# A change to a kernel

A Trainium2 kernel in raw Bass. Each change is traced through the code before it is run; then its result is given, and at the end why.

## The inputs

From the reference program:

~~~python
kernel_name = 'mk_seq_postln_d1_jaxref_r4_1a40e1'
_drawn_inputs = setup_inputs
def setup_inputs(seed: int=0):
    np.random.seed(seed)
    _w = jnp.asarray
    def _L0_attn_setup():
        import jax, jax.numpy as jnp
        import numpy as np
        import math
        B, N, E, D = (4, 2048, 256, 64)
        key = jax.random.key(seed)
        kx, kq, kk, kv, ko = jax.random.split(key, 5)
        x = jax.random.normal(kx, (B, N, E), dtype=jnp.float32)
        wq = jnp.sign(jax.random.normal(kq, (D, E), dtype=jnp.float32)) / math.sqrt(E)
        wk = jnp.sign(jax.random.normal(kk, (D, E), dtype=jnp.float32)) / math.sqrt(E)
        wv = jnp.sign(jax.random.normal(kv, (D, E), dtype=jnp.float32)) / math.sqrt(E)
        wo = jnp.sign(jax.random.normal(ko, (E, D), dtype=jnp.float32)) / math.sqrt(D)
        return {'x': x, 'wq': wq, 'wk': wk, 'wv': wv, 'wo': wo}
    _L0_attn_in = _L0_attn_setup()
    def _L0_ffn_setup():
        import jax, jax.numpy as jnp
        import numpy as np
        D_IN, D_HID = (256, 1024)
        def _ternary(key, shape):
            return jax.random.randint(key, shape, -1, 2).astype(jnp.float32)
        def _tlin(x, w, s):
            return jnp.einsum('bsi,oi->bso', x, w) * s
        key = jax.random.key(seed)
        ks = jax.random.split(key, 12)
        inv = lambda fan: 1.0 / np.sqrt(fan).astype(np.float32)
        return {'x': jax.random.normal(ks[0], (4, 512, D_IN), dtype=jnp.float32), 'w1_w': _ternary(ks[1], (D_HID, D_IN)), 'w1_s': jax.random.uniform(ks[2], (D_HID,), dtype=jnp.float32) * inv(D_IN), 'w2_w': _ternary(ks[3], (D_HID, D_IN)), 'w2_s': jax.random.uniform(ks[4], (D_HID,), dtype=jnp.float32) * inv(D_IN), 'h1_w': _ternary(ks[5], (D_HID, D_HID)), 'h1_s': jax.random.uniform(ks[6], (D_HID,), dtype=jnp.float32) * inv(D_HID), 'h2_w': _ternary(ks[7], (D_HID, D_HID)), 'h2_s': jax.random.uniform(ks[8], (D_HID,), dtype=jnp.float32) * inv(D_HID), 'w3_w': _ternary(ks[9], (D_IN, D_HID)), 'w3_s': jax.random.uniform(ks[10], (D_IN,), dtype=jnp.float32) * inv(D_HID)}
    _L0_ffn_in = _L0_ffn_setup()
    _d = {'L0_attn_x': _L0_attn_in['x'], 'L0_attn_wq': _L0_attn_in['wq'], 'L0_attn_wk': _L0_attn_in['wk'], 'L0_attn_wv': _L0_attn_in['wv'], 'L0_attn_wo': _L0_attn_in['wo'], 'L0_ffn_w1_w': _L0_ffn_in['w1_w'], 'L0_ffn_w1_s': _L0_ffn_in['w1_s'], 'L0_ffn_w2_w': _L0_ffn_in['w2_w'], 'L0_ffn_w2_s': _L0_ffn_in['w2_s'], 'L0_ffn_h1_w': _L0_ffn_in['h1_w'], 'L0_ffn_h1_s': _L0_ffn_in['h1_s'], 'L0_ffn_h2_w': _L0_ffn_in['h2_w'], 'L0_ffn_h2_s': _L0_ffn_in['h2_s'], 'L0_ffn_w3_w': _L0_ffn_in['w3_w'], 'L0_ffn_w3_s': _L0_ffn_in['w3_s']}
    _x0 = _d['L0_attn_x']
    _d['L0_attn_x'] = jax.random.normal(jax.random.fold_in(jax.random.key(seed), 1), (1, 4096, 256), dtype=_x0.dtype)
    del _x0
    return _d
def setup_inputs(seed=0):
    import zlib
    import numpy as np
    out = dict(_drawn_inputs(seed))
    spreads = {}
    factors = {'L0_ffn_w1_w': 8.0,
     'L0_ffn_w1_s': 8.0,
     'L0_ffn_w2_w': 8.0,
     'L0_ffn_w2_s': 8.0,
     'L0_ffn_h1_w': 8.0,
     'L0_ffn_h1_s': 8.0,
     'L0_ffn_h2_w': 8.0,
     'L0_ffn_h2_s': 8.0,
     'L0_ffn_w3_w': 8.0,
     'L0_ffn_w3_s': 8.0}
    for name, (base, spread) in spreads.items():
        noise = np.random.default_rng([zlib.crc32(name.encode()), seed]).standard_normal(out[name].shape)
        drawn = base * np.exp(spread * noise) if base else spread * noise
        out[name] = jnp.asarray(drawn.astype(out[name].dtype))
    for name, factor in factors.items():
        out[name] = (out[name] * factor).astype(out[name].dtype)
    return out
~~~

## The kernel

This version passes the check below. Parts that the changes do not touch are left out, as marked.

~~~python
import math
import concourse.bass as bass
from concourse import mybir
from contextlib import ExitStack
P = 128
TOK, E, D, HID = 4096, 256, 64, 1024
BLK = 512
NB = TOK // BLK
NP = NB // 2
TPB = BLK // P
EC = E // P
HC = HID // P
HALF = HID // 2
KH = HC // 2
EPS = 1e-5
CTX_SCALE = math.sqrt(3.0 / D)
NCST = 3
WCH = 1024
W1_AT, W2_AT = 0, EC * HID
NPROD = 7
USES = 18
# ... lines 22 to 29 stand in the diff
    return sum(2 if kind == "sums" else 1 for kind, _ in BIT_ORDER[:upto])
# ... lines 31 to 37 stand in the diff
def homes(p, l):
    a, b, c, d, e, f = quarters(p)
    return (a, b, c, d, e, f) if l == 0 else (f, e, b, a, c, d)
def slot_of(p, u):
    return (u - 2 if p == NP - 1 and u >= 16 else u) % SLOTS
def operand_home(p, u):
    if u < 2 * NPROD:
        x11, x21, x12, x22, t2, _ = homes(p, u // NPROD)
        return (x11, x21, t2, x11, x21, x12, x22)[u % NPROD]
    x11, x21, _, _, t2, c11 = homes(p, 1)
    return (c11, t2, x11, x21)[u - 2 * NPROD]
def build(nc, xT_in, xr_in, wkv_src, wq_in, wo_in, w1_in, w2_in, h1_in, h2_in, w3_src, sc_in, s3_in, out):
    f32, f32r, i32, u16 = mybir.dt.float32, mybir.dt.float32r, mybir.dt.int32, mybir.dt.uint16
    ALU, ACT, AX = mybir.AluOpType, mybir.ActivationFunctionType, mybir.AxisListType
    ctx = ExitStack()
    with ctx:
        def sem(name):
            return ctx.enter_context(nc.semaphore(name))
# ... lines 56 to 58 left out
        def sb(name, shape, dt=f32):
            at = top[0]
            top[0] = at + -(-math.prod(shape[1:]) * width[dt] // 32) * 32
            assert top[0] <= nc.sbuf_usable_end
            return nc.alloc_sbuf_tensor_at(name, shape, dt, offset=at)
        def over(name, at, shape, dt=f32):
            return nc.alloc_sbuf_tensor_at(name, shape, dt, offset=at)
        w12 = sb("w12", [P, 2 * EC * HID], f32r)
        w3_at = top[0]
        w3 = sb("w3", [P, HC, E], f32r)
        ring = sb("ring", [P, SLOTS, KH, HALF], f32r)
        q_at = top[0]
# ... lines 71 to 73 left out
        r_at = top[0]
        R = [sb(f"R{i}", [P, 2, KH, BLK], f32r) for i in range(SLOTS)]
        xr = sb("xr", [P, 4, TPB * E])
        x1T_at = top[0]
        x1T = [sb(f"x1T{i}", [P, 2, EC, BLK], f32r) for i in range(2)]
        qs_at = top[0]
        qs = [sb(f"qs{i}", [P, BLK], f32r) for i in range(2)]
        sg_at = top[0]
# ... lines 82 to 88 stand in the diff
        ones = sb("ones", [P, 1])
        nhalf = sb("nhalf", [P, TPB])
        eps = sb("eps", [P, TPB])
        nones = sb("nones", [P, TPB])
        shift = sb("shift", [P, 2, TPB])
        st = [sb(f"st{i}", [P, 2, TPB, 6]) for i in range(2)]
        mv = [sb(f"mv{i}", [P, 2, TPB, 2]) for i in range(2)]
# ... lines 96 to 110 stand in the diff
        unit = [over(f"unit{i}", unit_at[i], [P, 4, HALF]) for i in range(NU)]
        beside = [over(f"beside{i}", beside_at[i], [P, HALF]) for i in range(NU)]
        scaled = U[:, 1, 2:4, :].rearrange("p a n -> p (a n)").rearrange("p (t e) -> p t e", e=E)
        ps = ctx.enter_context(nc.psum_tensor("ps", [P, 8, BLK], f32))
        A, B = 0, 4
        w12_dram = nc.dram_tensor("w12_dram", (P, 2 * EC * HID), f32, kind="Internal").ap()
        q_dram = nc.dram_tensor("q_dram", (P, NB - 4, BLK), f32, kind="Internal").ap()
        w3_dram = nc.dram_tensor("w3_dram", (P, HC * E), f32, kind="Internal").ap()
        combos = nc.dram_tensor("combos", (P, 2, NPROD, KH, HALF), f32, kind="Internal").ap()
        combo_of = (5, 6, 0, 4, 3, 1, 2)
# ... lines 121 to 126 stand in the diff
        w3_relayed, w3_in = sem("w3_relayed"), sem("w3_in")
        unit_in = [sem(f"unit_in{i}") for i in range(NU)]
        unit_out = [sem(f"unit_out{i}") for i in range(NU)]
# ... lines 130 to 132 left out
        combo_step, combos_made, bits_done = sem("combo_step"), sem("combos_made"), sem("bits_done")
        flagsum, fsum_done, flag_done = sem("flagsum"), sem("fsum_done"), sem("flag_done")
        kv_ready, kv_out = sem("kv_ready"), sem("kv_out")
        et_ready, et_out = sem("et_ready"), sem("et_out")
        t1_ready, t1_hi, t1_lo = sem("t1_ready"), sem("t1_hi"), sem("t1_lo")
        q_ready, qhi_done, qlo_done = sem("q_ready"), sem("qhi_done"), sem("qlo_done")
        op_tile, op_ready, tr_ready = sem("op_tile"), sem("op_ready"), sem("tr_ready")
# ... lines 140 to 154 left out
        tile_sum = [sem(f"tile_sum{i}") for i in range(2)]
# ... lines 156 to 179 left out
        def rows_bank(b):
            if b < NB - 2:
                return A + 2 * (b % 2)
            return B + 2 * (b % 2)
        def rows_of(b):
            at = rows_bank(b)
# ... lines 186 to 196 stand in the diff
            sources = (h1_in, h2_in)
            def load_xT(f):
                sp.dma_start(xT[f][:, :], xT_in[:, f * TPB * E:(f + 1) * TPB * E]).then_inc(xT_here[f], 16)
            def store_q(b):
                sp.wait_ge(q_raw, b - 1)
                sp.dma_start(q_dram[:, b - 4, :], q_stage[b - 4][:, :]).then_inc(q_stored, 16)
            def load_q(b):
                sp.wait_ge(q_stored, 16 * (NB - 4))
                sp.dma_start(xr[:, b % 4, 0:BLK], q_dram[:, b - 4, :]).then_inc(xf_in[b % 4], 16)
            def load_rows(b):
                sp.dma_start(xr[:, b % 4, :], xr_in[:, b * TPB * E:(b + 1) * TPB * E]).then_inc(xf_in[b % 4], 16)
            def relay_w12(i):
                at = i * EC * HID
                sp.dma_start(w12_dram[:, at:at + EC * HID], (w1_in, w2_in)[i]).then_inc(w12_relayed[i], 16)
            def load_w12(i):
                at = i * EC * HID
                sp.wait_ge(w12_relayed[i], 16)
                sp.dma_start(w12[:, at:at + EC * HID].bitcast(f32), w12_dram[:, at:at + EC * HID]).then_inc(w12_in[i], 16)
# ... lines 215 to 223 left out
            def store_unit(i):
                sp.wait_ge(combos_made, i + 1)
                sp.dma_start(combos[:, i // KH, 0:4, i % KH, :], unit[i][:, :, :]).then_inc(unit_out[i], 16)
                sp.dma_start(combos[:, i // KH, 4, i % KH, :], beside[i][:, :]).then_inc(unit_out[i], 16)
            def load_ring(g):
                L, n = g // NPROD, g % NPROD
                if g >= SLOTS:
                    sp.wait_ge(prod, n_prod((g - SLOTS) // NPROD, (g - SLOTS) % NPROD, KH - 1))
                if L < 2 and n == 0:
                    sp.wait_ge(hidden_relayed[L], 32)
                if L < 2 and n == 2:
                    for i in range(L * KH, (L + 1) * KH):
                        sp.wait_ge(unit_out[i], UNIT_STORED)
                sp.dma_start(ring[:, g % SLOTS, :, :].bitcast(f32), combos[:, L % 2, combo_of[n], :, :]).then_inc(ring_in[g % SLOTS], 16)
            def store_block(b):
                if b == NB - 2:
                    sp.wait_ge(tail_norm, TPB)
                else:
                    sp.wait_ge(norm_done[1], b + 1)
                sp.dma_start(out[:, b * TPB * E:(b + 1) * TPB * E], xr[:, b % 4, :]).then_inc(stored[b % 2], 16)
# ... lines 244 to 250 stand in the diff
                sp.dma_start(dst, src).then_inc(cst_in, 16)
            relay_w12(0)
# ... lines 253 to 315 left out
            for q in range(TPB):
                sp.wait_ge(*((tile_norm[1], q + 1) if q < TPB - 1 else (last_norm[1], 1)))
                at = (NB - 1) * TPB * E + q * E
                sp.dma_start(out[:, at:at + E], xr[:, 3, q * E:(q + 1) * E]).then_inc(stored[1], 16)
            sp.wait_ge(stored[0], NP * 16)
            sp.wait_ge(stored[1], (NP - 1 + TPB) * 16)
        @block.gpsimd
        def _(pool):
# ... lines 324 to 329 left out
            nc.gpsimd.memset(eps[:, :], EPS).then_inc(made, 1)
            nc.gpsimd.memset(nones[:, :], -1.0).then_inc(made, 1)
# ... lines 332 to 338 stand in the diff
                    pool.wait_ge(op_ready, 1)
                if i >= 6:
                    pool.wait_ge(h_made, 2 * HC)
                nc.gpsimd.tensor_tensor(beside[i][:, :], w11, w21, ALU.subtract).then_inc(combo_step, 1)
                pool.wait_ge(combo_step, 3 * i + 1)
# ... lines 344 to 354 stand in the diff
                nc.gpsimd.tensor_tensor(ve[ln][:, k, :], mv[ln][:, k, :, 1], eps[:, :], ALU.add).then_inc(ve_done[ln], 1)
                pool.wait_ge(ve_done[ln], n)
                nc.gpsimd.tensor_tensor(rstd[ln][:, k, :], ve[ln][:, k, :], nhalf[:, :], ALU.pow).then_inc(rstd_done[ln], 1)
            def lo_of_last(c):
# ... lines 359 to 361 left out
                nc.gpsimd.tensor_tensor(r[:, 1, c, :], quarter[operand_home(p, u)][:, c, :], r[:, 0, c, :].bitcast(f32),
                                        ALU.subtract).then_inc(lo_tail, 1)
            def shift_of_block():
# ... lines 365 to 367 left out
                pool.wait_ge(rstd_done[1], NB - 1)
# ... lines 369 to 373 left out
            def inverse_deviation_tilewise(ln):
                for q in range(TPB):
                    pool.wait_ge(tile_aggr[ln], q + 1)
                    nc.gpsimd.tensor_tensor(ve[ln][:, ln, q:q + 1], mv[ln][:, ln, q, 1:2], eps[:, 0:1], ALU.add).then_inc(tile_ve[ln], 1)
                    pool.wait_ge(tile_ve[ln], q + 1)
                    nc.gpsimd.tensor_tensor(rstd[ln][:, ln, q:q + 1], ve[ln][:, ln, q:q + 1], nhalf[:, 0:1], ALU.pow).then_inc(tile_rstd[ln], 1)
                    if q < ACT_TILES[ln]:
                        shift_of_tile(ln, q)
# ... lines 382 to 386 left out
            def differences(p, l):
                L = 2 * p + l
                x11, _, x12, x22, t2 = (quarter[i] for i in homes(p, l)[:5])
                for c in range(KH):
# ... lines 391 to 399 left out
                    else:
                        pool.wait_ge(unit_out[0], UNIT_STORED)
                        pool.wait_ge(bits_done, n_bits("sums", 0))
                    nc.gpsimd.tensor_tensor(t2[:, c, :], x22[:, c, :], x12[:, c, :], ALU.subtract).then_inc(t_done, 1)
            def further_differences(p, l):
                L, u0 = 2 * p + l, NPROD * l
                x11, x21, _, _, t2 = (quarter[i] for i in homes(p, l)[:5])
                for c in range(KH):
                    pool.wait_ge(lo_done, n_split(p, u0, c))
                    pool.wait_ge(t_done, n_t(L, 2 * c + 1))
                    nc.gpsimd.tensor_tensor(x11[:, c, :], t2[:, c, :], x11[:, c, :], ALU.subtract).then_inc(t_done, 1)
                for c in range(KH):
# ... lines 412 to 420 stand in the diff
            combine(3)
            for p in range(NP):
# ... lines 423 to 443 left out
        def _(act):
            taken = [0]
            def bits(src, s, col):
                if taken[0]:
                    act.wait_ge(bits_done, taken[0])
                taken[0] += 1
# ... lines 450 to 455 stand in the diff
            def bits_of_whole(i):
                act.wait_ge(unit_in[i], 16)
                bits(unit[i][:, 0:3:2, :].bitcast(u16).rearrange("p a (n two) -> p a n two", two=2)[:, :, :, 0], 1 + i // KH, 3 * (i % KH))
            def bits_of_sums(i, parts=range(2)):
                act.wait_ge(combos_made, i + 1)
                if 0 in parts:
                    bits(low_halves(unit[i][:, :, :].rearrange("p a n -> p (a n)")), 1 + i // KH, 3 * (i % KH) + 1)
                if 1 in parts:
                    bits(low_halves(beside[i][:, :]), 1 + i // KH, 3 * (i % KH) + 2)
# ... lines 465 to 467 left out
            def raw_q(b):
                act.wait_ge(q_ready, b + 1)
                nc.scalar.copy(xr[:, b, 0:BLK] if b < 4 else q_stage[b - 4][:, :], ps[:, Q_BANK[b], :]).then_inc(q_raw, 1)
# ... lines 471 to 517 left out
            def hi(p, u, c):
# ... lines 519 to 523 left out
                elif u < NPROD:
                    beta, at = {0: (2 * p, 0), 1: (2 * p, KH), 6: (2 * p + 1, KH)}[n]
# ... lines 526 to 572 left out
            def hidden(p, l):
# ... lines 574 to 619 left out
                for j in range(KH):
                    gelu(p, l, 3, j)
                    if l == 0:
                        hi(p, u0 + 8, j)
# ... lines 624 to 672 stand in the diff
                if p < NP - 1:
                    beta = 2 * p + 2
                    for j in range(HC):
                        silu(beta, j, B)
# ... lines 677 to 690 left out
        def _(dve):
            def flag_out(s):
                dve.wait_ge(flagsum, s + 1)
                nc.vector.tensor_reduce(fsum[:, s:s + 1], flag_at(s), AX.X, ALU.max).then_inc(fsum_done, 1)
                dve.wait_ge(fsum_done, s + 1)
                nc.vector.tensor_scalar(flag[:, s:s + 1], fsum[:, s:s + 1], 0.0, None, ALU.is_gt).then_inc(flag_done, 1)
            def lo_of_q(b):
                lower = slice(D, 2 * D)
# ... lines 699 to 704 stand in the diff
                    nc.vector.tensor_tensor(x1T[b % 2][:, 1, c, :], ps[:, bank + c, :], x1T[b % 2][:, 0, c, :].bitcast(f32),
                                            ALU.subtract).then_inc(trlo_done, 1)
            def residual1(b, bank):
                dve.wait_ge(op_ready, b)
                dve.wait_ge(xf_in[b % 4], xf_rows(b))
                nc.vector.tensor_tensor(xr[:, b % 4, :], ps[:, bank:bank + 2, :].rearrange("p a n -> p (a n)"),
# ... lines 711 to 721 left out
            def stats(ln, b, n, tiles=range(TPB)):
# ... lines 723 to 729 left out
                for q in tiles:
                    last = nc.vector.bn_stats(st[ln][:, b % 2, q, :], y[:, q, :])
# ... lines 732 to 735 left out
                for q in range(TPB):
                    last = nc.vector.bn_aggr(mv[ln][:, b % 2, q, :], st[ln][:, b % 2, q, :])
                last.then_inc(aggr_done[ln], 1)
            def normalise(ln, b, n):
                y = xr[:, b % 4, :].rearrange("p (t e) -> p t e", e=E)
                dve.wait_ge(rstd_done[ln], n)
                for q in range(TPB):
                    last = nc.vector.tensor_scalar(y[:, q, :], y[:, q, :], mv[ln][:, b % 2, q, 0:1], rstd[ln][:, b % 2, q:q + 1],
# ... lines 744 to 769 left out
            def hidden(p, l):
# ... lines 771 to 801 left out
                for j in range(KH + 1):
                    if j < KH:
                        add_fourth(L, j)
                    if L == 0 and j == 1:
                        residual1(a, B)
                    if L == 0 and j == KH - 1:
                        residual1(b, B + 2)
                    if j > 0:
                        lo(p, u0 + 7, j - 1)
                if l == 0 and p > 0 and more:
# ... lines 812 to 820 stand in the diff
                if l == 1 and not more:
                    residual2(NB - 2)
# ... lines 823 to 835 left out
            for f in range(NB):
                dve.wait_ge(kv_ready, f + 1)
# ... lines 838 to 849 stand in the diff
            def normalised_tilewise(ln, b, add):
                y = xr[:, b % 4, :].rearrange("p (t e) -> p t e", e=E)
                for q in range(TPB):
                    add(q, y[:, q, :]).then_inc(tile_sum[ln], 1)
                    dve.wait_ge(tile_sum[ln], q + 1)
# ... lines 855 to 857 left out
                for q in range(ACT_TILES[ln], TPB):
                    dve.wait_ge(tile_rstd[ln], q + 1)
                    nc.vector.tensor_scalar(y[:, q, :], y[:, q, :], mv[ln][:, ln, q, 0:1], rstd[ln][:, ln, q:q + 1],
                                            ALU.subtract, ALU.mult).then_inc(last_norm[ln], 1)
            def attention_residual(q, y):
                dve.wait_ge(op_tile, q + 1)
                return nc.vector.tensor_tensor(y, ps[:, q, 0:E], y, ALU.add)
            def down_residual(q, y):
                dve.wait_ge(w3b, NP - 1 + q + 1)
                nc.vector.tensor_tensor(scaled[:, q, :], tail_rows(q), s3b[:, :], ALU.mult).then_inc(tile_scaled, 1)
                dve.wait_ge(tile_scaled, q + 1)
# ... lines 869 to 874 stand in the diff
            for j in range(HC):
                gate(0, 0, j, A)
# ... lines 877 to 884 left out
            for j in range(HC):
                if j == KH:
                    dve.wait_ge(q_stored, 16 * (NB - 4))
                gate(0, 1, j, A)
                if j == 0:
                    lo(0, 0, KH - 1)
# ... lines 891 to 897 stand in the diff
                if p < NP - 1:
                    beta = 2 * p + 2
                    for j in range(HC):
                        gate(p + 1, beta, j, B)
# ... lines 902 to 911 left out
                    for c in range(KH):
                        lo(p + 1, 1, c)
# ... lines 914 to 931 stand in the diff
                    pe.wait_ge(x_first, 16)
                else:
                    pe.wait_ge(xT_here[f], 16)
                if f >= 2:
                    pe.wait_ge(kv_out, f - 1)
                xt = xT[f].rearrange("p (t c n) -> p t c n", c=EC, t=TPB)
                for q in range(TPB):
                    if f == 0 and q == 1:
                        pe.wait_ge(xT_here[0], 16)
                    for c in range(EC):
                        last = nc.tensor.matmul(ps[:, f % 2, q * P:(q + 1) * P], xt[:, q, c, :], wkv[:, c, :],
                                                start=c == 0, stop=c == EC - 1)
                last.then_inc(kv_ready, 1)
            def energy(f):
                pe.wait_ge(kv_out, f + 1)
                for q in range(TPB):
                    k, v = kv[f % 2][:, q * P:q * P + D], kv[f % 2][:, q * P + D:(q + 1) * P]
                    last = nc.tensor.matmul(ps[0:D, 2, 0:D], v, k, start=(f == 0 and q == 0),
                                            stop=(f == NB - 1 and q == TPB - 1))
                last.then_inc(et_ready, 1)
# ... lines 952 to 954 left out
            def attention_tile(b, q, to):
                for part in range(2):
                    if b == 0 and q == 0:
                        pe.wait_ge((t1_hi, t1_lo)[part], 1)
                    last = nc.tensor.matmul(to, qs[b % 2][:, q * P:(q + 1) * P], T1s[:, part, :], start=part == 0, stop=part == 1)
                return last
            def attention_out(b, to):
                pe.wait_ge(qlo_done, b + 1)
                for q in range(TPB):
                    last = attention_tile(b, q, to(q))
                last.then_inc(op_ready, 1)
            def transposed_tile(b, q, bank):
                y = xr[:, b % 4, :].rearrange("p (t e) -> p t e", e=E)
                for c in range(EC):
                    last = nc.tensor.transpose(ps[:, bank + c, q * P:(q + 1) * P], y[:, q, c * P:(c + 1) * P], ident[:, :])
                return last
            def transposes(b, bank):
                pe.wait_ge(norm_done[0], b)
                for q in range(TPB):
# ... lines 974 to 983 stand in the diff
            def exact(ap):
                return ap
            def plain(ap):
                return ap.bitcast(f32)
            def stages_from(s, stages):
                if s == len(stages):
                    return
                load_flag(s)
                with pe.If(inexact[s] == 0):
                    stages[s](exact)
                    stages_from(s + 1, stages)
                with pe.Else():
                    for n in range(s, len(stages)):
                        pe.wait_ge(flag_done, n + 1)
                        stages[n](plain)
# ... lines 999 to 1009 left out
            def l1(beta, base, view, side=None):
                for t in range(2 * HC):
                    j, at = t // 2, (W1_AT, W2_AT)[t % 2]
# ... lines 1013 to 1015 left out
                    for n in range(2 * EC):
                        c, part = (n % EC, n // EC) if t == 0 else (n // 2, n % 2)
# ... lines 1018 to 1020 left out
                        last = nc.tensor.matmul(ps[:, base + t % 4, :], w, view(x1T[beta % 2][:, part, c, :]),
# ... lines 1022 to 1025 left out
            def bank_free(p, l, n, j):
# ... lines 1027 to 1047 left out
                elif n == 5:
                    pe.wait_ge(add_done, n_add(L, 0, j))
                    if p < NP - 1 and l == 1 and j == 0:
                        pe.wait_ge(trlo_done, EC * (2 * p + 4))
                else:
                    pe.wait_ge(add_done, n_add(L, 1, j))
            def product(p, l, n, view):
                L, u = 2 * p + l, NPROD * l + n
                g = NPROD * L + n
                bank = B if n in (0, 2, 3, 4) else A
# ... lines 1058 to 1064 stand in the diff
                    for k in range(KH):
                        if j == 0:
                            pe.wait_ge(lo_done, n_split(p, u, k))
                        w = view(ring[:, g % SLOTS, k, j * P:(j + 1) * P])
                        for part in range(2):
                            last = nc.tensor.matmul(ps[:, bank + j, :], w, view(R[slot_of(p, u)][:, part, k, :]),
                                                    start=n in (0, 1, 5) and k == 0 and part == 0,
                                                    stop=n in (1, 4, 6) and k == KH - 1 and part == 1, skip_group_check=True)
                    last.then_inc(prod, 1)
            def hidden(p, l, view):
                L = 2 * p + l
                more = p < NP - 1
                a, b = 2 * p + 2, 2 * p + 3
                for n in range(4):
                    product(p, l, n, view)
                if more and l == 1:
                    for i in range(2):
                        pe.wait_ge(add_done, n_add(L, 0, 2 * i + 1))
                        transposes(a + i, A + 2 * i)
                product(p, l, 4, view)
                product(p, l, 5, view)
                if l == 0 and more:
                    for i in range(2):
                        pe.wait_ge(gelu_done, n_gelu(L, 1, 2 * i + 1))
# ... lines 1089 to 1095 stand in the diff
                product(p, l, 6, view)
            def w3_half(b, half, view):
                p, u = b // 2, 14 + 2 * (b % 2) + half
                at = {14: 0, 15: KH, 16: KH, 17: 0}[u]
# ... lines 1100 to 1107 left out
                for k in range(KH):
                    pe.wait_ge(lo_done, n_split(p, u, k))
                    w = view(w3[:, at + k, :])
                    for q in range(TPB):
                        for part in range(2):
                            last = nc.tensor.matmul(rows_of(b)[:, q, :], view(slot[:, part, k, q * P:(q + 1) * P]), w,
# ... lines 1114 to 1121 left out
            def w3_last(view):
                p, L = NP - 1, 2 * NP - 1
                def tile(u, q):
                    first = u == 16
                    slot, at = R[slot_of(p, u)], KH if first else 0
                    if first:
                        pe.wait_ge(*((gelu_done, n_gelu(L, 1, 2 + q)) if q < 2 else (add_done, n_add(L, 2, q - 2))))
                    for k in range(KH):
                        if q == 0:
                            pe.wait_ge(*((lo_tail, k + 1) if first else (lo_done, n_split(p, 16, k))))
                        for part in range(2):
                            last = nc.tensor.matmul(tail_rows(q), view(slot[:, part, k, q * P:(q + 1) * P]), view(w3[:, at + k, :]),
                                                    start=first and k == 0 and part == 0, stop=not first and k == KH - 1 and part == 1,
                                                    skip_group_check=True)
                    if not first:
                        last.then_inc(w3b, 1)
                for u, q in ((16, 0), (16, 1), (16, 2), (17, 0), (16, 3), (17, 1), (17, 2), (17, 3)):
                    tile(u, q)
            pe.wait_ge(zeros_made, 1)
# ... lines 1141 to 1167 stand in the diff
            def attention_half(h):
                pe.wait_ge(qlo_done, 2)
                pe.wait_ge(q_raw, 4 + h)
# ... lines 1171 to 1190 stand in the diff
                        transposes(1, 6)
# ... lines 1192 to 1202 stand in the diff
                        hidden(p, 0, view)
                        hidden(p, 1, view)
                    if p < NP - 1:
                        l1(2 * p + 2, B, view)
                        w3_half(2 * p, 0, view)
                        w3_half(2 * p, 1, view)
                        w3_half(2 * p + 1, 0, view)
                        l1(2 * p + 3, B, view)
# ... lines 1211 to 1217 stand in the diff
def kernel(**inputs):
    import numpy as np
# ... lines 1220 to 1245 left out
~~~

## The check

Each version is built for the chip and then run in the instruction-level simulator with its race detector on. The run must end, and the outputs must be finite and agree with the reference within bounds. A version can fail by a data race, a semaphore race, a deadlock, NaN or inf, wrong values, a read of memory that it has not written, or a refusal by the build. The simulator fills memory that was never written with NaN and refuses most reads of bytes that still belong to an earlier tile.

## Change 1, to the kernel above

~~~diff
--- before.py
+++ after.py
@@ -22,8 +22,8 @@
 SLOTS = 3
 NU = 2 * KH
 BITS = 3 * KH
-BIT_ORDER = [("whole", 0), *[("w12", i) for i in range(4)], ("whole", 1), ("sums", 0), ("sums", 1),
-             ("whole", 2), ("whole", 3), ("sums", 2), ("sums", 3), ("whole", 4), ("whole", 5), ("sums", 4),
+BIT_ORDER = [("wq", 0), ("whole", 0), *[("w12", i) for i in range(4)], ("whole", 1), ("whole", 2), ("sums", 0), ("whole", 3),
+             ("sums", 1), ("sums", 2), ("sums", 3), ("whole", 4), ("whole", 5), ("sums", 4),
              ("whole", 6), ("whole", 7), ("sums", 5), ("sums", 6), ("sums", 7), ("w3", 0), ("w3", 1)]
 def n_bits(what, i):
     upto = BIT_ORDER.index((what, i)) + 1
@@ -31,7 +31,8 @@
 WARM_START = 7
 TR1_AFTER = 4
 ACT_TILES = (2, 3)
-Q_BETWEEN = 5
+Q_BETWEEN = 4
+FLAGS = 5
 Q_BANK = (4, 5, 6, 7, 5, 4, 5, 3)
 def quarters(p):
     return (0, 1, 2, 3, 4, 5) if p % 2 == 0 else (1, 0, 3, 2, 5, 4)
@@ -82,7 +83,6 @@
         sg = sb("sg", [P, 2, BLK])
         junk = sb("junk", [P, 2 * WCH], mybir.dt.uint8)
         T1s = sb("T1s", [2 * D, 2, E], f32r)
-        wq = sb("wq", [P, EC, 2 * D])
         s3b = sb("s3b", [P, E])
         sc = sb("sc", [P, 4, HC])
         ident = sb("ident", [P, P])
@@ -96,15 +96,19 @@
         ve = [sb(f"ve{i}", [P, 2, TPB]) for i in range(2)]
         rstd = [sb(f"rstd{i}", [P, 2, TPB]) for i in range(2)]
         lowf = sb("lowf", [P, 4, BITS])
-        fsum = sb("fsum", [1, 4])
-        flag = sb("flag", [1, 4], i32)
+        fsum = sb("fsum", [1, FLAGS])
+        flag = sb("flag", [1, FLAGS], i32)
         kv = [over(f"kv{i}", q_at + 2048 * i, [P, BLK]) for i in range(2)]
         wkv = over("wkv", q_at + 4096, [P, EC, 2 * D])
         wo = over("wo", q_at + 5120, [D, E])
         ET = over("ET", q_at + 6144, [D, 2, D])
         zeros = over("zeros", q_at + 8192, [P, BLK], mybir.dt.bfloat16)
         q_stage = [over(f"q_stage{i}", q_at + 3 * 8192 + 2048 * i, [P, BLK]) for i in range(NB - 4)]
+        wq = over("wq", q_at + 2 * 8192, [P, EC, 2 * D])
+        wqr = over("wqr", q_at + 2 * 8192 + 1024, [P, EC, 2 * D], f32r)
         xT = [over(f"xT{f}", r_at + 4096 * f, [P, TPB * E]) for f in range(NB)]
+        xhi = [over(f"xhi{i}", x1T_at + 4096 * i, [P, EC, BLK], f32r) for i in range(4)]
+        xlo = [over(f"xlo{f}", r_at + 4096 * f, [P, TPB * E], f32r) for f in range(NB)]
         t2_at, c11_at = q_at + 4 * 8192, q_at + 5 * 8192
         unit_at = (t2_at, r_at + 2 * 16384, r_at + 2 * 16384 + 8192, u_at, u_at + 8192, w3_at, x1T_at, x1T_at + 8192)
         beside_at = (c11_at, c11_at + 2048, c11_at + 4096, c11_at + 6144, qs_at, qs_at + 2048, sg_at + 2048, sg_at)
@@ -121,6 +125,7 @@
         wkv_in, wq_here, cst_in, x_first = sem("wkv_in"), sem("wq_in"), sem("cst_in"), sem("x_first")
         xT_here = [sem(f"xT_in{f}") for f in range(NB)]
         q_raw, q_stored = sem("q_raw"), sem("q_stored")
+        wq_rounded, xhi_done, xlo_done = sem("wq_rounded"), sem("xhi_done"), sem("xlo_done")
         xf_in = [sem(f"xf_in{i}") for i in range(4)]
         w12_relayed = [sem(f"w12_relayed{i}") for i in range(2)]
         w12_in = [sem(f"w12_in{i}") for i in range(2)]
@@ -186,11 +191,13 @@
             return ps[:, at:at + 2, :].rearrange("p a n -> p (a n)").rearrange("p (t e) -> p t e", e=E)
         def tail_rows(q):
             return ps[:, (B + 2, B + 3, A, A + 1)[q], 0:E]
+        def tiles_of(x):
+            return x.rearrange("p (t c n) -> p c t n", c=EC, t=TPB)
         def low_halves(ap):
             return ap.bitcast(u16).rearrange("p (n two) -> p n two", two=2)[:, :, 0]
         def flag_at(s):
-            bank = (A + 3, B + 3, B + 3, B)[s]
-            return ps[0:1, bank, 0:(4 * BITS if s == 3 else BITS)]
+            bank = (A + 3, A, B + 3, B + 3, B)[s]
+            return ps[0:1, bank, 0:(1, BITS, BITS, BITS, 4 * BITS)[s]]
         block = ctx.enter_context(nc.Block())
         @block.sync
         def _(sp):
@@ -244,7 +251,6 @@
             sp.dma_start(xT[0][:, 0:E], xT_in[:, 0:E]).then_inc(x_first, 16)
             sp.dma_start(xT[0][:, E:TPB * E], xT_in[:, E:TPB * E]).then_inc(xT_here[0], 16)
             load_xT(1)
-            sp.dma_start(wq[:, :, :], wq_in).then_inc(wq_here, 16)
             for f in range(2, NB):
                 load_xT(f)
             for dst, src in ((wo[:, :], wo_in), (sc[:, :, :], sc_in), (s3b[:, :], s3_in.partition_broadcast(P))):
@@ -332,7 +338,7 @@
             nc.gpsimd.memset(lowf[:, :, :], 0.0).then_inc(made, 1)
             pool.wait_ge(made, 7)
             def combine(i):
-                w11, w21, _, w22 = (unit[i][:, a, :] for a in range(4))
+                w11, w21, w12_, w22 = (unit[i][:, a, :] for a in range(4))
                 pool.wait_ge(unit_in[i], 16)
                 pool.wait_ge(bits_done, n_bits("whole", i))
                 if i in (4, 5):
@@ -344,11 +350,8 @@
                 nc.gpsimd.tensor_tensor(w21, w21, w22, ALU.add).then_inc(combo_step, 1)
                 pool.wait_ge(combo_step, 3 * i + 2)
                 nc.gpsimd.tensor_tensor(w11, w21, w11, ALU.subtract).then_inc(combo_step, 1)
-                if i != 1:
-                    last_sum(i)
-            def last_sum(i):
                 pool.wait_ge(combo_step, 3 * i + 3)
-                nc.gpsimd.tensor_tensor(unit[i][:, 2, :], unit[i][:, 2, :], unit[i][:, 0, :], ALU.subtract).then_inc(combos_made, 1)
+                nc.gpsimd.tensor_tensor(w12_, w12_, w11, ALU.subtract).then_inc(combos_made, 1)
             def inverse_deviation(ln, n):
                 k = (n - ln) % 2
                 pool.wait_ge(aggr_done[ln], n)
@@ -412,9 +415,8 @@
                     pool.wait_ge(lo_done, n_split(p, u0 + 1, c))
                     nc.gpsimd.tensor_tensor(x21[:, c, :], x21[:, c, :], t2[:, c, :], ALU.subtract).then_inc(t_done, 1)
             combine(0)
+            inverse_deviation_tilewise(0)
             combine(1)
-            inverse_deviation_tilewise(0)
-            last_sum(1)
             inverse_deviation(0, 1)
             pool.wait_ge(norm_done[0], 1)
             combine(2)
@@ -450,6 +452,15 @@
                 n = math.prod(src.shape[1:])
                 dst = junk[:, 0:n] if len(src.shape) == 2 else junk[:, 0:n].rearrange("p (a n) -> p a n", a=src.shape[1])
                 nc.scalar.activation(dst, src, ACT.Copy, accum_out=lowf[:, s, col:col + 1]).then_inc(bits_done, 1)
+            def bits_of_wq():
+                bits(low_halves(wq[:, :, :].rearrange("p c n -> p (c n)")), 0, BITS - 1)
+            def high_x(f):
+                act.wait_ge(xT_here[f], 16)
+                if f == 0:
+                    act.wait_ge(x_first, 16)
+                if f >= 4:
+                    act.wait_ge(q_ready, f - 3)
+                nc.scalar.copy(xhi[f % 4].rearrange("p c (t n) -> p c t n", t=TPB), tiles_of(xT[f])).then_inc(xhi_done, 1)
             def bits_of_w12(i):
                 act.wait_ge(w12_in[i // EC], 16)
                 bits(low_halves(w12[:, i * WCH:(i + 1) * WCH]), 0, i)
@@ -624,49 +635,61 @@
                     elif not more:
                         hi(p, u0 + 10, j)
             nc.scalar.dma_start(wkv[:, :, :], wkv_src).then_inc(wkv_in, 16)
+            nc.scalar.dma_start(wq[:, :, :], wq_in).then_inc(wq_here, 16)
             act.wait_ge(made, 7)
             nc.scalar.activation(rstd[1][:, 0, 0:1], ones[:, :], ACT.Silu)
+            act.wait_ge(wq_here, 16)
+            bits_of_wq()
+            nc.scalar.copy(wqr[:, :, :], wq[:, :, :]).then_inc(wq_rounded, 1)
+            for f in range(4):
+                high_x(f)
             hi_of_q(0)
+            high_x(4)
             hi_of_q(1)
+            high_x(5)
+            raw_q(2)
+            high_x(6)
+            raw_q(3)
+            high_x(7)
             bits_of_whole(0)
-            raw_q(2)
-            raw_q(3)
-            for i in range(4):
-                bits_of_w12(i)
-            raw_q(4)
-            bits_of_whole(1)
-            bits_of_sums(0, range(1))
+            bits_of_w12(0)
+            bits_of_w12(1)
             act.wait_ge(t1_ready, 1)
             nc.scalar.activation(T1s[:, 0, :], ps[:, 3, 0:E], ACT.Copy, scale=CTX_SCALE).then_inc(t1_hi, 1)
-            bits_of_sums(0, range(1, 2))
+            raw_q(4)
+            bits_of_w12(2)
+            bits_of_w12(3)
             raw_q(5)
             for q in range(ACT_TILES[0]):
                 normalise_tile(0, 0, q, q + 1, tile_norm[0])
+            bits_of_whole(1)
             raw_q(6)
             hi_of_transposed(0, 6)
             raw_q(7)
-            bits_of_sums(1)
             act.wait_ge(cst_in, 16 * NCST)
             for j in range(HC):
                 silu(0, j, A)
-                if j == 1:
+                if j == 0:
                     bits_of_whole(2)
-                if j == 3:
-                    bits_of_whole(3)
+                if j == 2:
+                    bits_of_sums(0)
                 if j == TR1_AFTER:
                     hi_of_transposed(1, 6)
                 if j >= KH:
                     hi(0, 0, j - KH)
+                if j == 6:
+                    bits_of_whole(3)
             for j in range(HC):
                 silu(1, j, A)
                 if j == 0:
-                    bits_of_sums(2)
+                    bits_of_sums(1)
                 if j < KH:
                     hi(0, 1, j)
-                if j == 4:
+                if j == 3:
+                    bits_of_sums(2)
+                if j == 5:
                     bits_of_sums(3)
-                if j == 6:
-                    bits_of_whole(4)
+            bits_of_whole(4)
             for p in range(NP):
                 hidden(p, 0)
                 hidden(p, 1)
@@ -699,6 +722,11 @@
                 raw = ps[lower, Q_BANK[b], :] if b < 2 else xr[lower, b % 4, 0:BLK]
                 dve.wait_ge(qhi_done, b + 1)
                 nc.vector.tensor_tensor(qs[b % 2][lower, :], raw, qs[b % 2][lower, :].bitcast(f32), ALU.subtract).then_inc(qlo_done, 1)
+            def low_x(f):
+                dve.wait_ge(kv_ready, f + 1)
+                dve.wait_ge(xhi_done, f + 1)
+                nc.vector.tensor_tensor(tiles_of(xlo[f]), tiles_of(xT[f]), xhi[f % 4].bitcast(f32).rearrange("p c (t n) -> p c t n", t=TPB),
+                                        ALU.subtract).then_inc(xlo_done, 1)
             def lo_of_transposed(b, bank):
                 for c in range(EC):
                     dve.wait_ge(trhi_done, b * EC + (c + 1))
@@ -812,9 +840,9 @@
                     residual1(a, B)
                     residual1(b, B + 2)
                 if L == 0:
-                    flag_out(2)
+                    flag_out(3)
                 if p == 0 and l == 1:
-                    flag_out(3)
+                    flag_out(4)
                 if l == 1 and not more:
                     for c in range(KH):
                         lo(p, u0 + 8, c)
@@ -838,12 +866,16 @@
                 if f >= 2:
                     dve.wait_ge(et_ready, f - 1)
                 nc.vector.tensor_copy(kv[f % 2][:, :], ps[:, f % 2, :]).then_inc(kv_out, 1)
+                if f < NB - 1:
+                    low_x(f)
+                if f == 0:
+                    flag_out(0)
                 if 1 <= f <= 2:
                     lo_of_q(f - 1)
-            flag_out(0)
             dve.wait_ge(et_ready, NB)
             nc.vector.tensor_copy(ET[:, :, :], ps[0:D, 2, 0:D].unsqueeze(1).broadcast_to([D, 2, D])).then_inc(et_out, 1)
             dve.wait_ge(t1_ready, 1)
+            low_x(NB - 1)
             dve.wait_ge(t1_hi, 1)
             nc.vector.scalar_tensor_tensor(T1s[:, 1, :], ps[:, 3, 0:E], CTX_SCALE, T1s[:, 0, :].bitcast(f32),
                                            ALU.mult, ALU.subtract).then_inc(t1_lo, 1)
@@ -869,6 +901,7 @@
                 return nc.vector.tensor_tensor(y, scaled[:, q, :], y, ALU.add)
             dve.wait_ge(xf_in[0], xf_rows(0))
             normalised_tilewise(0, 0, attention_residual)
+            flag_out(1)
             lo_of_transposed(0, 6)
             residual1(1, 4)
             dve.wait_ge(cst_in, 16 * NCST)
@@ -891,7 +924,7 @@
                 elif j <= KH:
                     lo(0, 1, j - 1)
                 if j == 5:
-                    flag_out(1)
+                    flag_out(2)
             for p in range(NP):
                 hidden(p, 0)
                 hidden(p, 1)
@@ -914,18 +947,19 @@
             normalised_tilewise(1, NB - 1, down_residual)
         @block.tensor
         def _(pe):
-            q_taken = [0]
-            def q_pieces(n):
-                for _ in range(n):
-                    b, h, c = q_taken[0] // 4, q_taken[0] // 2 % 2, q_taken[0] % 2
-                    q_taken[0] += 1
-                    if h == 0 and c == 0:
+            def q_pieces(pieces, view):
+                for n in pieces:
+                    b, part, c = n // 4, n // 2 % 2, n % 2
+                    if part == 0 and c == 0:
+                        pe.wait_ge(xhi_done, b + 1)
                         if b >= 4:
                             pe.wait_ge(*((qlo_done, 2), (qlo_done, 1), (q_raw, 3), (tile_sum[0], TPB))[b - 4])
-                    xt = xT[b].rearrange("p (t c n) -> p t c n", c=EC, t=TPB)
-                    last = nc.tensor.matmul(ps[:, Q_BANK[b], h * 2 * P:(h + 1) * 2 * P], wq[:, c, :], xt[:, 2 * h:2 * h + 2, c, :],
-                                            start=c == 0, stop=c == EC - 1)
-                    if h == 1 and c == 1:
+                    if part == 1 and c == 0:
+                        pe.wait_ge(xlo_done, b + 1)
+                    x = xhi[b % 4][:, c, :] if part == 0 else tiles_of(xlo[b])[:, c, :, :]
+                    last = nc.tensor.matmul(ps[:, Q_BANK[b], :], wqr[:, c, :] if view is exact else wq[:, c, :], view(x),
+                                            start=part == 0 and c == 0, stop=part == 1 and c == 1)
+                    if part == 1 and c == 1:
                         last.then_inc(q_ready, 1)
             def kv_products(f):
                 if f == 0:
@@ -974,10 +1008,15 @@
                     last = transposed_tile(b, q, bank)
                 last.then_inc(tr_ready, 1)
             def flag_sum(s):
-                pe.wait_ge(bits_done, (n_bits("w12", 3), n_bits("sums", KH - 1), n_bits("sums", NU - 1), n_bits("w3", 1))[s])
-                at = lowf[:, :, :].rearrange("p s c -> p (s c)") if s == 3 else lowf[:, s, :]
+                pe.wait_ge(bits_done, (n_bits("wq", 0), n_bits("w12", 3), n_bits("sums", KH - 1), n_bits("sums", NU - 1), n_bits("w3", 1))[s])
+                if s == 0:
+                    at = lowf[:, 0, BITS - 1:BITS]
+                elif s < FLAGS - 1:
+                    at = lowf[:, s - 1, :]
+                else:
+                    at = lowf[:, :, :].rearrange("p s c -> p (s c)")
                 nc.tensor.matmul(flag_at(s), ones[:, :], at, start=True, stop=True).then_inc(flagsum, 1)
-            inexact = [None] * 4
+            inexact = [None] * FLAGS
             def load_flag(s):
                 pe.wait_ge(flag_done, s + 1)
                 inexact[s] = pe.value_load(flag[0:1, s:s + 1], min_val=0, max_val=1)
@@ -1058,7 +1097,7 @@
                 for j in range(KH):
                     if L == 0 and n == 6 and j == KH - 1:
                         pe.wait_ge(sum_done[0], 3)
-                        flag_sum(2)
+                        flag_sum(3)
                     bank_free(p, l, n, j)
                     if j == 0:
                         pe.wait_ge(ring_in[g % SLOTS], 16 * (g // SLOTS + 1))
@@ -1089,7 +1128,7 @@
                         attention_out(a + i, lambda q, at=B + 2 * i: ps[:, at + q // 2, q % 2 * E:(q % 2 + 1) * E])
                 if p == 0 and l == 1:
                     pe.wait_ge(gelu_done, n_gelu(L, 1, 0))
-                    flag_sum(3)
+                    flag_sum(4)
                 if not more and l == 1:
                     w3_half(NB - 2, 0, view)
                     w3_half(NB - 2, 1, view)
@@ -1141,27 +1180,41 @@
             keep_clock(WARM_START, 3)
             pe.wait_ge(wkv_in, 16)
             kv_products(0)
-            for f in range(1, NB):
-                kv_products(f)
-                if f == 1:
-                    pe.wait_ge(wq_here, 16)
-                if f == NB - 1:
-                    flag_sum(0)
-                energy(f - 1)
-                if f <= Q_BETWEEN:
-                    q_pieces(4)
-            energy(NB - 1)
-            pe.wait_ge(cst_in, 16 * NCST)
-            q_pieces(1)
-            pe.wait_ge(et_out, 1)
-            pe.wait_ge(fsum_done, 1)
-            nc.tensor.matmul(ps[:, 3, 0:E], ET[:, :, :].rearrange("p a d -> p (a d)"), wo[:, :],
-                             start=True, stop=True).then_inc(t1_ready, 1)
-            q_pieces(3)
             pe.wait_ge(made, 7)
-            pe.wait_ge(qlo_done, 1)
-            for q in range(TPB):
-                attention_tile(0, q, ps[:, q, 0:E]).then_inc(op_tile, 1)
+            flag_sum(0)
+            kv_products(1)
+            energy(0)
+            def front(view):
+                pe.wait_ge(wq_rounded, 1)
+                q_pieces(range(4), view)
+                for f in range(2, NB):
+                    kv_products(f)
+                    energy(f - 1)
+                    if f <= Q_BETWEEN:
+                        q_pieces(range(4 * (f - 1), 4 * f), view)
+                energy(NB - 1)
+                pe.wait_ge(cst_in, 16 * NCST)
+                q_pieces(range(16, 18), view)
+                pe.wait_ge(et_out, 1)
+                pe.wait_ge(fsum_done, 1)
+                nc.tensor.matmul(ps[:, 3, 0:E], ET[:, :, :].rearrange("p a d -> p (a d)"), wo[:, :],
+                                 start=True, stop=True).then_inc(t1_ready, 1)
+                q_pieces(range(18, 23), view)
+                pe.wait_ge(qlo_done, 1)
+                for q in range(TPB):
+                    attention_tile(0, q, ps[:, q, 0:E]).then_inc(op_tile, 1)
+                q_pieces(range(23, 28), view)
+                pe.wait_ge(q_raw, 2)
+                transposed_first(0)
+                q_pieces(range(28, 30), view)
+                transposed_first(1)
+                q_pieces(range(30, 32), view)
+                pe.wait_ge(tile_sum[0], 1)
+                flag_sum(1)
+                transposed_first(2)
+                attention_half(0)
+                transposed_first(3).then_inc(tr_ready, 1)
+                attention_half(1).then_inc(op_ready, 1)
             def transposed_first(q):
                 pe.wait_ge(*((tile_norm[0], q + 1) if q < ACT_TILES[0] else (last_norm[0], q - ACT_TILES[0] + 1)))
                 return transposed_tile(0, q, 6)
@@ -1171,20 +1224,7 @@
                 for q in (2 * h, 2 * h + 1):
                     last = attention_tile(1, q, ps[:, 4 + h, q % 2 * E:(q % 2 + 1) * E])
                 return last
-            taken_by_branch = q_taken[0]
             def first_l1(view):
-                q_taken[0] = taken_by_branch
-                q_pieces(3)
-                pe.wait_ge(q_raw, 2)
-                transposed_first(0)
-                q_pieces(2)
-                transposed_first(1)
-                q_pieces(2)
-                transposed_first(2)
-                attention_half(0)
-                transposed_first(3).then_inc(tr_ready, 1)
-                q_pieces(1)
-                attention_half(1).then_inc(op_ready, 1)
                 def side(t):
                     if t == 2 * TR1_AFTER + 1:
                         pe.wait_ge(trlo_done, EC)
@@ -1192,11 +1232,11 @@
                 def flag_side(t):
                     if t == HC + 4:
                         pe.wait_ge(trlo_done, 2 * EC)
-                        flag_sum(1)
+                        flag_sum(2)
                 l1(0, A, view, side)
                 l1(1, A, view, flag_side)
-            stages_from(0, (first_l1, lambda view: hidden(0, 0, view), lambda view: hidden(0, 1, view)))
-            load_flag(3)
+            stages_from(0, (front, first_l1, lambda view: hidden(0, 0, view), lambda view: hidden(0, 1, view)))
+            load_flag(FLAGS - 1)
             def rest(view):
                 for p in range(NP):
                     if p > 0:
@@ -1211,7 +1251,7 @@
                         w3_half(2 * p + 1, 1, view)
                     else:
                         w3_last(view)
-            with pe.If(inexact[3] == 0):
+            with pe.If(inexact[FLAGS - 1] == 0):
                 rest(exact)
             with pe.Else():
                 rest(plain)
~~~

### Trace

**1. Hunks, in order.**
- `BIT_ORDER` gains ("wq", 0) first and is reordered. `FLAGS = 5`, `Q_BETWEEN = 4`.
- `wq` leaves its own space for q_at+16384. `wqr` sits 1024 bytes after it. `xhi[0..3]` lie over x1T and `xlo[f]` lies over xT[f].
- Semaphores `wq_rounded`, `xhi_done` and `xlo_done` are new. `flag_at` takes banks (3, 0, 7, 7, 4).
- The wq DMA moves from SP to ACT.
- Pool: `last_sum` is folded into `combine`, and `inverse_deviation_tilewise(0)` precedes `combine(1)`.
- ACT: `bits_of_wq` and `high_x` are added, and the bit sums are reordered.
- DVE: `low_x` is added and the flag indices shift.
- PE: `q_pieces(pieces, view)` becomes a high and low sum, `front` becomes stage 0 of five flags, and `first_l1` shrinks.

**2. Overlays in bytes.** xT[f] and xlo[f] are 4096 bytes each at r_at, 32768 in all, which is R0 and R1. unit1 starts at r_at+32768, so there is no overlap. xhi takes 4×4096 = 16384 bytes, exactly x1T[0] and x1T[1]. wq spans q_at+16384..17408 and wqr runs to 18432. q_stage starts at 24576, zeros at 8192 and kv, wkv, wo and ET end below 8192, so quarter 2 is otherwise empty until the gates fill it. Those follow l1, which PE issues after the last q piece. SBUF use shrinks by about 1 KiB.

**3. Is xT[f] overwritten too soon?** `low_x(f)` waits `kv_ready, f + 1` (PE's k/v reading ended) and `xhi_done, f + 1` (ACT's reading ended). It subtracts in place with the same pattern on input and output. tensor_tensor has no 2-port mode, as the Trainium skill's Vector engine page says, so the two-halves hazard of overlapping operands does not arise. For f=0, `high_x` waits both `xT_here[0]` and `x_first`, so both load parts have landed.

**4. Is an xhi slot refilled too soon?** `high_x(4)` writes xhi[0] after `q_ready` ≥ 1. That increment sits on piece 3 (part 1, c 1), which comes after the PE wait `xlo_done` ≥ 1. So DVE's reading of xhi[0] and PE's are both over. f=7 needs q_ready 4, which is the same argument with b=3. At the far end, `hi_of_transposed(0, 6)` writes xhi[0] after `raw_q(6)`, whose wait q_ready 7 covers b=4. `lo_of_transposed` writes xhi[1] (b=5) behind that ACT work. x1T[1] covers b=6 and b=7, and `raw_q(7)` waits q_ready 8 before either part is written.

**5. PE, ACT and DVE start-up.** PE: kv 0, made 7, then `flag_sum(0)` waiting bits_done 1. ACT issues `bits_of_wq` right after its own wq DMA and made 7. DVE copies kv 0, runs `low_x(0)` (xhi_done 1), then `flag_out(0)`. PE goes on with kv 1, energy 0 and `load_flag(0)`. ACT waits q_ready 1 in `hi_of_q(0)` only after four `high_x`, which need loads alone. DVE f=1 ends with `lo_of_q(0)`, and PE has by then pieces 0..3. f=2 ends with `lo_of_q(1)`. PE gives pieces 4..7 after energy 1, whose kv_out 2 comes before the DVE stop.

**6. Middle and end of front.** Pieces 8..15 need xlo_done 3 and 4, given in DVE trips 2 and 3. Pieces 16,17 go to bank 5 with qlo_done 2. T1 waits et_out, and DVE reaches that before the deferred `low_x(7)`. T1 goes to bank 3 after fsum_done 1, so flag 0's bank has been read. Pieces 18..22 need xlo_done 5 and 6, both from the loop. The attention tiles need t1_hi, which ACT issues before `raw_q(4)`, and t1_lo. Piece 23 yields q_ready 6, which `raw_q(5)` awaits. Pieces 24..27 reuse bank 5 with q_raw 3 (raw_q 2, 3, 4).

`transposed_first(0)` needs banks 6 and 7, which q_raw 2 frees, and tile_norm 1, which follows `raw_q(5)` on ACT. Bank 3 for b=7 waits tile_sum 4. `attention_half(1)` in bank 5 waits q_raw 5, which is `raw_q(6)`. No cycle appears.

**7. Flag 1 in bank 0.** Bank 0 holds attention tile 0, and `pe.wait_ge(tile_sum[0], 1)` says DVE consumed it. `flag_out(1)` comes after `normalised_tilewise`, whose last_norm increments PE needs later, so neither blocks the other. l1 rewrites bank 0 only after flag_done 2, waited both by `load_flag(1)` and by the plain loop (`n + 1`).

**8. Bit order against ACT issue order.** ACT issues wq, whole 0, w12 0..3, whole 1, whole 2 (j=0), sums 0 (j=2), whole 3 (j=6), then sums 1, 2, 3 at j=0, 3, 5, then whole 4. This equals the list. `flag_sum(2)` at t=12 needs sums 3, issued after silu(1,5), whose matmuls are t=10,11. It also needs combos_made 4, and `combine(3)` needs whole 3 from the first loop. Pool's `combine(1)` needs whole 1, issued before `raw_q(6)`, so `inverse_deviation(0, 1)` still arrives before TR1_AFTER's transposes. The SP order of unit loads is left out and is not guessed at.

**9. lowf columns.** wq uses slot 0, column 11, and w12 uses columns 0..3. Flag 0 reads [P,1] only. Flag 1 reads 12 columns including wq, and flag 4 reads all 48. The lowf memset is waited through made 7.

**10. Operands.** Exact uses wqr (f32r, rounded by ACT) with xhi or xlo. Plain uses wq with bitcast f32. Output is [128,512], one bank; the moving xlo view is [128,4,128], also 512. The 4-D views of `high_x` and `low_x` have three free dims. `xhi[f % 4].bitcast(f32)` is called on the whole tensor, where other printed bitcasts follow a slice; `.rearrange` on whole tensors is common in the printed code. No printed line shows it refused.

**11. A group across a branch.** `energy(0)` opens bank 2's group outside the If, and energies 1..7 run inside either branch. At run time only one branch executes, so start comes once, then accumulation, then stop. Other groups in between lie in other banks, and first_mm clears only its own bank by the Trainium skill's PSUM page. If a group check followed trace order, the Else copy would start after a stop. No printed line shows such a check at build time, so this stays a residual doubt.

**12. Values.** wq is ±1/16, so its rounding loses nothing. xhi plus xlo recovers x closely, as the other split products do. Pieces of one b all accumulate from one start to one stop, and no other matmul touches that bank meanwhile: T1 falls between pieces 17 and 18, but in bank 3 against bank 5.

**13. Weighing.** No race, cycle or unwritten read came out. The riskiest new access is the in-place `xlo` write over xT, closed by `dve.wait_ge(kv_ready, f + 1)` and `dve.wait_ge(xhi_done, f + 1)`. Build refusals over the whole-tensor bitcast or the split energy group are the main remaining risk. The forecast is a pass.

Verdict before the run: it passes the check (chance of passing: 77 in 100).

### Result

The version passed the check. It also gave the right result on a Trainium2 chip.

## Why change 1 passed

A near version deadlocked:

~~~text
DeadlockException: Deadlock detected!
simulate(): machine quiescent with 55 timeline(s) still parked — deadlock:
  core 0 I-1015: parked on SemWait { wait: SyncWait { sync_type: semaphore, id: 160, ant_name: Some("t1_ready"), wait_mode: sem_ge_imm, wait_value: Some(1), wait_reg: None }, receive_overhead_ns: 8 }
  core 0 I-168: parked on SemWait { wait: SyncWait { sync_type: semaphore, id: 112, ant_name: Some("q_raw"), wait_mode: sem_ge_imm, wait_value: Some(3), wait_reg: None }, receive_overhead_ns: 0 }
[cut]
~~~

From that version to this one (the hunks that bear on the fault; one other is left out):

~~~diff
--- before.py
+++ after.py
@@ -197,5 +197,5 @@
             return ap.bitcast(u16).rearrange("p (n two) -> p n two", two=2)[:, :, 0]
         def flag_at(s):
-            bank = (A + 3, A + 3, B + 3, B + 3, B)[s]
+            bank = (A + 3, A, B + 3, B + 3, B)[s]
             return ps[0:1, bank, 0:(1, BITS, BITS, BITS, 4 * BITS)[s]]
         block = ctx.enter_context(nc.Block())
@@ -873,5 +873,4 @@
                 if 1 <= f <= 2:
                     lo_of_q(f - 1)
-            flag_out(1)
             dve.wait_ge(et_ready, NB)
             nc.vector.tensor_copy(ET[:, :, :], ps[0:D, 2, 0:D].unsqueeze(1).broadcast_to([D, 2, D])).then_inc(et_out, 1)
@@ -903,4 +902,5 @@
             dve.wait_ge(xf_in[0], xf_rows(0))
             normalised_tilewise(0, 0, attention_residual)
+            flag_out(1)
             lo_of_transposed(0, 6)
             residual1(1, 4)
@@ -1190,6 +1190,4 @@
                 for f in range(2, NB):
                     kv_products(f)
-                    if f == NB - 1:
-                        flag_sum(1)
                     energy(f - 1)
                     if f <= Q_BETWEEN:
@@ -1199,5 +1197,5 @@
                 q_pieces(range(16, 18), view)
                 pe.wait_ge(et_out, 1)
-                pe.wait_ge(fsum_done, 2)
+                pe.wait_ge(fsum_done, 1)
                 nc.tensor.matmul(ps[:, 3, 0:E], ET[:, :, :].rearrange("p a d -> p (a d)"), wo[:, :],
                                  start=True, stop=True).then_inc(t1_ready, 1)
@@ -1207,4 +1205,15 @@
                     attention_tile(0, q, ps[:, q, 0:E]).then_inc(op_tile, 1)
                 q_pieces(range(23, 28), view)
+                pe.wait_ge(q_raw, 2)
+                transposed_first(0)
+                q_pieces(range(28, 30), view)
+                transposed_first(1)
+                q_pieces(range(30, 32), view)
+                pe.wait_ge(tile_sum[0], 1)
+                flag_sum(1)
+                transposed_first(2)
+                attention_half(0)
+                transposed_first(3).then_inc(tr_ready, 1)
+                attention_half(1).then_inc(op_ready, 1)
             def transposed_first(q):
                 pe.wait_ge(*((tile_norm[0], q + 1) if q < ACT_TILES[0] else (last_norm[0], q - ACT_TILES[0] + 1)))
~~~

The fragile place is the second flag's sum. `flag_sum(1)` waits on `n_bits("w12", 3)`, which is 6 under the new `BIT_ORDER`. ACT issues only four sums (wq, whole 0, w12 0 and 1) before `act.wait_ge(t1_ready, 1)`; `bits_of_w12(2)` and `(3)` follow it. The sum must therefore stand after the matmul that increments `t1_ready`. The passing version places it after `q_pieces(range(30, 32), view)`. By then `transposed_first(0)` has waited for `tile_norm[0]`, which ACT gives only after `bits_of_w12(3)`.

The near version called `flag_sum(1)` at `f == NB - 1`, ahead of that matmul. PE waited for 6 sums, ACT for `t1_ready`. DVE's `flag_out(1)` stood before `ET`, and `pe.wait_ge(fsum_done, 2)` would have closed the same cycle. Likely I-1015 is ACT's `t1_ready` wait and I-168 is SP's `store_q(4)`, which needs `q_raw` 3: only `raw_q(2)` and `raw_q(3)` precede the stop. The printed part does not show PE.

The late place needs another bank, because bank 3 holds T1 and then q block 7. Bank 0 is free once `pe.wait_ge(tile_sum[0], 1)` passes. The rule, waits that close a cycle across in-order queues, comes from the code; the message confirms it.

The trace in hindsight. The forecast was right. Steps 5 to 8 carried it, but none closed the near fault directly: step 7 tested `flag_sum(1)` for its bank and for `flag_out(1)`, never its `bits_done` wait of 6 against ACT's `t1_ready` stop. Step 8 matched ACT's order to the list without placing that wait on PE. Step 6 did show that `tile_norm` 1 "follows `raw_q(5)` on ACT", which implies the sixth sum.

The pass settles step 10's whole-tensor bitcast and step 11's energy group across the branch. Step 8 left the SP load order open as unprinted. Step 2's "otherwise empty until the gates fill it" leaned on left-out lines, as did step 12's wq values, since the host packing is not printed.

To carry over. When a flag reduction and the counted sums that feed it move between queues, count how many sums the producing engine issues before each of its own waits, and check that the consumer's wait does not precede, in its own queue, the instruction that satisfies one of those that stand before the last awaited sum.
